# A change to a kernel

A Trainium2 kernel in Tile for eight cores. Each change is traced through the code before it is run; then its result is given, and at the end why.

## The inputs

From the reference program:

~~~python
kernel_name = 'mk_prb_d1_jaxref_r4_728603'
~~~

The reference program's inputs, by name, type and shape, before any split over the cores:

~~~text
L0_attn_x: bfloat16 [16, 1024, 256]
L0_attn_log_A: bfloat16 [256, 32]
L0_attn_B_w: bfloat16 [32, 256]
L0_attn_B_b: bfloat16 [32]
L0_attn_C_w: bfloat16 [32, 256]
L0_attn_C_b: bfloat16 [32]
L0_attn_D_skip: bfloat16 [256]
L0_attn_dt_w: bfloat16 [256, 256]
L0_attn_dt_b: bfloat16 [256]
L0_ffn_wg: bfloat16 [256, 8]
L0_ffn_w1: bfloat16 [8, 256, 1024]
L0_ffn_b1: bfloat16 [8, 1024]
L0_ffn_w2: bfloat16 [8, 1024, 256]
L0_ffn_b2: bfloat16 [8, 256]
~~~

## The kernel

This version passes the check below. Parts that the changes do not touch are left out, as marked.

~~~python
import numpy as np
import concourse.bass as bass
import concourse.tile as tile
from concourse import mybir
from concourse.kernels.custom_comms.mesh import tile_mesh_allgather_device
BF = mybir.dt.bfloat16
F32 = mybir.dt.float32
I32 = mybir.dt.int32
U32 = mybir.dt.uint32
ACTF = mybir.ActivationFunctionType
OP = mybir.AluOpType
AX = mybir.AxisListType
NCORE = 8
S = 1024
D = 256
NST = 32
E = 8
H = 1024
NT = 16
CAP = 4096
NSLOT_T = 39
NG = 4
GN = NST // NG
def input_shard_spec():
    return {"L0_attn_x": (("core_a", "core_b", "hbm"), None, None)}
def kernel(tc: tile.TileContext, ins: dict, outs: list) -> None:
    nc = tc.nc
    x = ins["L0_attn_x"]
    out = outs[0]
    groups = [list(range(NCORE))]
    eye = np.eye(128, dtype=np.float32)
    ident_d = nc.inline_tensor(eye, name="c_ident")
    upper_d = nc.inline_tensor(np.triu(np.ones((128, 128), np.float32), 1), name="c_upper")
    sel_d = nc.inline_tensor(
        np.kron(np.eye(8, dtype=np.float32), np.ones((1, 128), np.float32)), name="c_sel"
    )
    iota8_d = nc.inline_tensor(np.arange(8, dtype=np.float32)[None, :], name="c_iota8")
    iotaj_d = nc.inline_tensor(
        np.repeat(np.arange(40, dtype=np.float32), 8)[None, :], name="c_iotaj"
    )
    before_d = nc.inline_tensor(np.tril(np.ones((8, 8), np.float32), -1), name="c_before")
    from contextlib import ExitStack
    with ExitStack() as stk:
        cst = stk.enter_context(tc.tile_pool(name="cst", bufs=1))
        big = stk.enter_context(tc.tile_pool(name="big", bufs=1))
        tmp = stk.enter_context(tc.tile_pool(name="tmp", bufs=2))
        rep = stk.enter_context(tc.tile_pool(name="rep", bufs=GN + 2))
        lop = stk.enter_context(tc.tile_pool(name="lop", bufs=3))
        ysp = stk.enter_context(tc.tile_pool(name="ysp", bufs=2 * NG + 1))
        ffp = stk.enter_context(tc.tile_pool(name="ffp", bufs=2))
        dr = stk.enter_context(tc.tile_pool(name="dr", bufs=1, space=bass.MemoryType.DRAM))
        psU = stk.enter_context(tc.psum_pool(name="psU", bufs=2))
        psY = stk.enter_context(tc.psum_pool(name="psY", bufs=1))
        psM = stk.enter_context(tc.psum_pool(name="psM", bufs=2))
        def mtile(shape, dt=F32):
            return psM.tile(shape, dt, name="m", tag="m")
        nc.scalar.preload_act_table_set("natural_log_exp_and_others")
        x_sb = big.tile([128, NT, D], BF, name="x_sb")
        for s in range(2):
            for q in range(2):
                eng = nc.sync if q == 0 else nc.scalar
                lo = s * 8 + q * 4
                eng.dma_start(
                    out=x_sb[:, lo : lo + 4, :],
                    in_=x[s, q * 512 : (q + 1) * 512, :].rearrange("(i p) d -> p i d", p=128),
                )
        ident = cst.tile([128, 128], BF, name="ident")
        nc.gpsimd.dma_start(out=ident[:], in_=ident_d[:, :])
        upper = cst.tile([128, 128], BF, name="upper")
        nc.gpsimd.dma_start(out=upper[:], in_=upper_d[:, :])
        sel = cst.tile([128, 1024], BF, name="sel")
        nc.vector.memset(sel[:], 0.0)
        nc.gpsimd.dma_start(out=sel[0:8, :], in_=sel_d[:, :])
        iota8 = cst.tile([128, 8], F32, name="iota8")
        nc.sync.dma_start(out=iota8[:], in_=iota8_d[0:1, :].partition_broadcast(128).rearrange("p o e -> p (o e)"))
        iotaj = cst.tile([1, 40, 8], F32, name="iotaj")
        nc.sync.dma_start(out=iotaj[:], in_=iotaj_d[0:1, :].rearrange("o (j e) -> o j e", e=8))
        pid = nc.sync.partition_id()
        before = cst.tile([128, 8], F32, name="before")
        nc.sync.dma_start(
            out=before[:],
            in_=before_d[bass.ds(pid, 1), :].partition_broadcast(128).rearrange("p o e -> p (o e)"),
        )
        ones = cst.tile([128, 128], BF, name="ones")
        nc.vector.memset(ones[:], 1.0)
        dtw = tmp.tile([128, 2, D], BF, name="dtw", bufs=1)
        nc.scalar.dma_start(out=dtw[:], in_=ins["L0_attn_dt_w"][:, :].rearrange("(k p) d -> p k d", p=128))
        bcw = tmp.tile([64, D], BF, name="bcw", bufs=1)
        nc.scalar.dma_start(out=bcw[0:32, :], in_=ins["L0_attn_B_w"][:, :])
        nc.scalar.dma_start(out=bcw[32:64, :], in_=ins["L0_attn_C_w"][:, :])
        wg = cst.tile([128, 2, E], BF, name="wg")
        nc.sync.dma_start(out=wg[:], in_=ins["L0_ffn_wg"][:, :].rearrange("(k p) e -> p k e", p=128))
        dtb = cst.tile([128, 2], BF, name="dtb")
        nc.sync.dma_start(out=dtb[:], in_=ins["L0_attn_dt_b"][:].rearrange("(k p) -> p k", p=128))
        dsk = cst.tile([128, 2], BF, name="dsk")
        nc.sync.dma_start(out=dsk[:], in_=ins["L0_attn_D_skip"][:].rearrange("(k p) -> p k", p=128))
        cb = cst.tile([32, 1], BF, name="cb")
        nc.sync.dma_start(out=cb[:], in_=ins["L0_attn_C_b"][:].rearrange("(p o) -> p o", o=1))
        bb = cst.tile([128, NST], BF, name="bb")
        nc.sync.dma_start(
            out=bb[:],
            in_=ins["L0_attn_B_b"][:].rearrange("(o n) -> o n", o=1).partition_broadcast(128).rearrange("p o n -> p (o n)"),
        )
        logA = tmp.tile([128, 2, NST], BF, name="logA", bufs=1)
        nc.sync.dma_start(out=logA[:], in_=ins["L0_attn_log_A"][:, :].rearrange("(k p) n -> p k n", p=128))
        negA = cst.tile([128, 2, NST], F32, name="negA")
        nc.scalar.activation(negA[:], logA[:], ACTF.Exp)
        nc.vector.tensor_scalar(negA[:], negA[:], -1.0, None, OP.mult)
        dtb_f = cst.tile([128, 2], F32, name="dtb_f")
        nc.vector.tensor_copy(dtb_f[:], dtb[:])
        cb_f = cst.tile([32, 1], F32, name="cb_f")
        nc.vector.tensor_copy(cb_f[:], cb[:])
        eps = cst.tile([128, 1], F32, name="eps")
        nc.vector.memset(eps[:], 1e-5)
        wT = cst.tile([128, 2, D], BF, name="wT")
        bcT = cst.tile([128, 2, 64], BF, name="bcT")
        pt = mtile([128, 2, D], BF)
        for k in range(2):
            for m in range(2):
                nc.tensor.transpose(pt[:, k, m * 128 : (m + 1) * 128], dtw[:, m, k * 128 : (k + 1) * 128], ident[:])
        nc.scalar.copy(wT[:], pt[:])
        pt = mtile([128, 2, 64], BF)
        for k in range(2):
            nc.tensor.transpose(pt[:, k, :], bcw[:, k * 128 : (k + 1) * 128], ident[0:64, 0:64])
        nc.scalar.copy(bcT[:], pt[:])
        diagD = cst.tile([128, 2, 128], BF, name="diagD")
        dsk_f = cst.tile([128, 2], F32, name="dsk_f")
        nc.vector.tensor_copy(dsk_f[:], dsk[:])
        for k in range(2):
            nc.vector.tensor_scalar(diagD[:, k, :], ident[:], dsk_f[:, k : k + 1], None, OP.mult)
        mv = cst.tile([128, NT, 2], F32, name="mv")
        rstd = cst.tile([128, NT], F32, name="rstd")
        xn = big.tile([128, NT, D], BF, name="xn")
        xnT = big.tile([128, 2, NT * 128], BF, name="xnT")
        def stats(lo, hi):
            sts = []
            for i in range(lo, hi):
                st = tmp.tile([128, nc.vector.BN_STATS_DIM], F32, name="bnst", bufs=8)
                nc.vector.bn_stats(st[:], x_sb[:, i, :])
                sts.append(st)
            for i in range(lo, hi):
                nc.vector.bn_aggr(mv[:, i, :], sts[i - lo][:])
            lv = tmp.tile([128, 8], F32, name="lv")
            nc.scalar.activation(lv[:, 0 : hi - lo], mv[:, lo:hi, 1], ACTF.Ln, bias=eps[:])
            nc.scalar.activation(rstd[:, lo:hi], lv[:, 0 : hi - lo], ACTF.Exp, scale=-0.5)
        def normalise(lo, hi):
            for i in range(lo, hi):
                nc.vector.tensor_scalar(
                    xn[:, i, :], x_sb[:, i, :], mv[:, i, 0:1], rstd[:, i : i + 1], OP.subtract, OP.mult
                )
        def flip(dst, src, lo):
            p = mtile([128, 2, 512], BF)
            for k in range(2):
                for j in range(4):
                    nc.tensor.transpose(
                        p[:, k, j * 128 : (j + 1) * 128], src[:, lo + j, k * 128 : (k + 1) * 128], ident[:]
                    )
            nc.scalar.copy(dst[:, :, lo * 128 : (lo + 4) * 128], p[:])
        dt = big.tile([128, 2, NT * 128], F32, name="dt")
        wTok = big.tile([128, NT, D], BF, name="wTok")
        b_sb = big.tile([128, NT, NST], BF, name="b_sb")
        c_dram = [dr.tile([NST, S], BF, name="c_dram%d" % s) for s in range(2)]
        def proj_b(s, nb):
            pb = mtile([128, 4, NST])
            lo = s * 8 + nb * 4
            for j in range(4):
                for k in range(2):
                    nc.tensor.matmul(
                        pb[:, j, :],
                        lhsT=xnT[:, k, (lo + j) * 128 : (lo + j + 1) * 128],
                        rhs=bcT[:, k, 0:32],
                        start=k == 0,
                        stop=k == 1,
                    )
            nc.vector.tensor_tensor(
                b_sb[:, lo : lo + 4, :], pb[:], bb[:].unsqueeze(1).to_broadcast([128, 4, NST]), OP.add
            )
        def proj_c(s):
            c_sb = tmp.tile([32, 1024], BF, name="c_sb", bufs=1)
            for nb in range(2):
                pc = mtile([32, 512])
                for k in range(2):
                    nc.tensor.matmul(
                        pc[:],
                        lhsT=bcT[:, k, 32:64],
                        rhs=xnT[:, k, s * 1024 + nb * 512 : s * 1024 + (nb + 1) * 512],
                        start=k == 0,
                        stop=k == 1,
                    )
                nc.scalar.activation(
                    c_sb[:, nb * 512 : (nb + 1) * 512], pc[:], ACTF.Identity, bias=cb_f[:, 0:1]
                )
            nc.sync.dma_start(out=c_dram[s][:, :], in_=c_sb[:])
        def proj_dt(s, hf, nb):
            c0 = s * 1024 + nb * 512
            cols = slice(c0, c0 + 512)
            z = mtile([128, 512])
            for k in range(2):
                nc.tensor.matmul(
                    z[:], lhsT=wT[:, k, hf * 128 : (hf + 1) * 128], rhs=xnT[:, k, cols], start=k == 0, stop=k == 1
                )
            a = tmp.tile([128, 512], F32, name="sp_a")
            r = tmp.tile([128, 512], F32, name="sp_r")
            nc.scalar.activation(a[:], z[:], ACTF.Abs, bias=dtb_f[:, hf : hf + 1])
            if s == 0:
                nc.vector.tensor_scalar(r[:], z[:], dtb_f[:, hf : hf + 1], 0.0, OP.add, OP.max)
            else:
                nc.scalar.activation(r[:], z[:], ACTF.Relu, bias=dtb_f[:, hf : hf + 1])
            nc.scalar.activation(a[:], a[:], ACTF.Exp, scale=-1.0)
            nc.scalar.activation(a[:], a[:], ACTF.Ln, bias=1.0)
            eng = nc.vector if s == 0 else nc.gpsimd
            eng.tensor_tensor(dt[:, hf, cols], r[:], a[:], OP.add)
            w = tmp.tile([128, 512], BF, name="w")
            eng.tensor_tensor(w[:], dt[:, hf, cols], xnT[:, hf, cols], OP.mult)
            return w
        def proj_w(s, hf, nb, w):
            p = mtile([128, 4, 128], BF)
            for j in range(4):
                nc.tensor.transpose(p[:, j, :], w[:, j * 128 : (j + 1) * 128], ident[:])
            lo = s * 8 + nb * 4
            nc.scalar.copy(wTok[:, lo : lo + 4, hf * 128 : (hf + 1) * 128], p[:])
        y_parts = {}
        reps = {}
        cost = {"P": 0.0, "D": 0.0}
        def rep_load(s, n):
            nc.sync.dma_start(
                out=reps[s, n][0][:],
                in_=c_dram[s][n : n + 1, :].partition_broadcast(128).rearrange("p o t -> p (o t)"),
            )
        def rep_tiles(s, n, load=True):
            cr = rep.tile([128, 1024], BF, name="cr")
            dg = rep.tile([128, 8, 128], BF, name="dg")
            nc.gpsimd.affine_select(
                out=dg[:],
                in_=b_sb[:, s * 8 : (s + 1) * 8, n : n + 1].to_broadcast([128, 8, 128]),
                pattern=[[0, 8], [1, 128]],
                compare_op=OP.is_equal,
                fill=0.0,
                base=0,
                channel_multiplier=-1,
            )
            cost["P"] += 1.05
            reps[s, n] = cr, dg
            if load:
                rep_load(s, n)
        units = [
            (s, g, hf, g * GN + q)
            for s in range(2) for g in range(NG) for hf in range(2) for q in range(GN)
        ]
        NU = len(units)
        ab, uu, hh, hcs, ys_ps = {}, {}, {}, {}, {}
        def emit_a(i):
            s, g, hf, n = units[i]
            t = lop.tile([128, 1024], F32, name="ab", tag="abar", bufs=4)
            nc.scalar.activation(t[:], dt[:, hf, s * 1024 : (s + 1) * 1024], ACTF.Exp, scale=negA[:, hf, n : n + 1])
            ab[i] = t
        def emit_u(i):
            s, g, hf, n = units[i]
            u = psU.tile([128, 1024], F32, name="u", tag="u")
            dg = reps[s, n][1]
            for j in range(8):
                nc.tensor.matmul(
                    u[:, j * 128 : (j + 1) * 128],
                    lhsT=wTok[:, s * 8 + j, hf * 128 : (hf + 1) * 128],
                    rhs=dg[:, j, :],
                    start=True,
                    stop=True,
                )
            uu[i] = u
        def emit_s(i):
            h = lop.tile([128, 1024], BF, name="h", tag="h", bufs=4)
            nc.vector.tensor_tensor_scan(h[:], ab.pop(i)[:], uu.pop(i)[:], 0.0, OP.mult, OP.add)
            hh[i] = h
            cost["D"] += 2.19
        def emit_h(i, eng):
            s, g, hf, n = units[i]
            hc = lop.tile([128, 1024], BF, name="hc", tag="hc", bufs=4)
            eng.tensor_tensor(hc[:], hh.pop(i)[:], reps[s, n][0][:], OP.mult)
            hcs[i] = hc
        def emit_n(i):
            s, g, hf, n = units[i]
            q = n - g * GN
            if q == 0:
                ys_ps[0] = [psY.tile([128, 512], F32, name="y%d" % nb) for nb in range(2)]
            hc = hcs.pop(i)
            for nb in range(2):
                nc.tensor.matmul(
                    ys_ps[0][nb][:], lhsT=ident[:], rhs=hc[:, nb * 512 : (nb + 1) * 512],
                    start=q == 0, stop=q == GN - 1,
                )
            if q == GN - 1:
                ys = ysp.tile([128, 1024], BF, name="ys")
                for nb in range(2):
                    nc.scalar.copy(ys[:, nb * 512 : (nb + 1) * 512], ys_ps[0][nb][:])
                y_parts[s, hf, g] = ys
        gate = cst.tile([128, NT, 2], F32, name="gate")
        slot = cst.tile([128, NT, 2], I32, name="slot")
        te = cst.tile([1, 40], I32, name="te")
        xd = dr.tile([40 * 128, D], BF, name="xd")
        od = dr.tile([40 * 128, D], BF, name="od")
        R = {}
        sh = [128, NT, E]
        sh4 = [128, NT, 2, E]
        def r_tile(name, shape, dt_=F32):
            R[name] = tmp.tile(shape, dt_, name="r_" + name, bufs=1)
            return R[name]
        def router_0():
            zero = ffp.tile([128, 1024], BF, name="zero", tag="hT")
            nc.gpsimd.memset(zero[:], 0.0)
            nc.sync.dma_start(
                out=xd[:, :].rearrange("(a p b) d -> p a (b d)", p=128, b=4),
                in_=zero[:].unsqueeze(1).to_broadcast([128, 10, 1024]),
            )
            R["xT"] = big.tile([128, 2, NT * 128], BF, name="xT", tag="xT")
        def router_1():
# ... lines 316 to 335 left out
            cost["D"] += 0.9
        def router_2(lo):
            for j in range(lo, lo + 8):
                nc.vector.max(R["mx"][:, j, :], R["lg"][:, j, :])
            for j in range(lo, lo + 8):
                nc.vector.max_index(R["ix"][:, j, :], R["mx"][:, j, :], R["lg"][:, j, :])
            cost["D"] += 1.25
# ... lines 343 to 368 left out
        def router_4():
            tot, pre = R["tot"], R["pre"]
            cum = tot
            for lv, stp in enumerate((1, 2, 4, 8)):
                nx = tmp.tile([128, NT, 2 * E], F32, name="cum%d" % (lv % 2), tag="cum%d" % (lv % 2), bufs=1)
# ... lines 374 to 381 left out
            every = r_tile("every", [128, 8, 2 * E])
# ... lines 383 to 386 left out
        def router_5():
# ... lines 388 to 404 left out
            t2 = tmp.tile(sh4, F32, name="t2", tag="cum0", bufs=1)
# ... lines 406 to 417 left out
        scattered = []
        def scatter(j):
            for k in range(2):
                w = nc.gpsimd.indirect_dma_start(
                    out=xd[:, :],
                    out_offset=bass.IndirectOffsetOnAxis(ap=slot[:, j, k : k + 1].bitcast(U32), axis=0),
                    in_=xn[:, j, :],
                    in_offset=None,
                )
                tc.declare_no_dep(w.ins, group="scatter", reason="the slots of two scatters differ")
                tc.add_to_no_dep_group("scatter", w.ins)
                scattered.append(w)
            cost["P"] += 1.95
        def router_6():
# ... lines 432 to 446 left out
            nc.vector.tensor_tensor(gate[:, :, 0], den[:], loc[:, :, 0], OP.mult)
            nc.vector.tensor_tensor(ed[:], ed[:], den[:], OP.mult)
            nc.vector.tensor_tensor(gate[:, :, 1], ed[:], loc[:, :, 1], OP.mult)
            cost["D"] += 1.8
        w1, b1, w2, b2 = (ins["L0_ffn_" + k] for k in ("w1", "b1", "w2", "b2"))
        bias_t = [cst.tile([128, 128 + D], BF, name="bias%d" % k) for k in range(2)]
        for t in bias_t:
            nc.vector.memset(t[:], 0.0)
        row0 = cst.tile([128, 128], BF, name="row0")
        nc.vector.memset(row0[:], 0.0)
        nc.vector.memset(row0[0:1, :], 1.0)
        F = {}
        def ffn_load(j):
            ev = nc.sync.value_load(te[0:1, j : j + 1], min_val=0, max_val=7)
            w1s = ffp.tile([128, 2, H], BF, name="w1s")
            nc.sync.dma_start(out=w1s[:], in_=w1[bass.ds(ev, 1), :, :].rearrange("o (k p) h -> p (o k) h", p=128))
            w2s = ffp.tile([128, 8, D], BF, name="w2s")
            nc.sync.dma_start(out=w2s[:], in_=w2[bass.ds(ev, 1), :, :].rearrange("o (k p) d -> p (o k) d", p=128))
            bs = bias_t[j % 2]
            nc.sync.dma_start(out=bs[0:8, 0:128], in_=b1[bass.ds(ev, 1), :].rearrange("o (k p) -> (o k) p", p=128))
            nc.sync.dma_start(out=bs[0:1, 128:], in_=b2[bass.ds(ev, 1), :])
            xg = ffp.tile([128, D], BF, name="xg")
            rd = nc.sync.dma_start(out=xg[:], in_=xd[j * 128 : (j + 1) * 128, :])
            for w in scattered:
                tc.add_manual_dep(
                    rd.ins, w.ins.name,
                    mybir.DependencyInfo(mybir.DependencyClass.Sync, mybir.DependencyReason.DATA),
                    reason="rows of the slots",
                )
            F[j] = [w1s, w2s, bs, xg]
        def ffn_flip(j):
            xg = F[j][3]
            p = mtile([128, 2, 128], BF)
            for k in range(2):
                nc.tensor.transpose(p[:, k, :], xg[:, k * 128 : (k + 1) * 128], ident[:])
            xgT = ffp.tile([128, 2, 128], BF, name="xgT")
            nc.scalar.copy(xgT[:], p[:])
            hT = ffp.tile([128, 8, 128], BF, name="hT")
            F[j] += [xgT, hT]
        def ffn_up(j, q):
# ... lines 487 to 492 left out
            for c in range(4):
                for k in range(2):
                    nc.tensor.matmul(
# ... lines 496 to 498 left out
                        start=False,
                        stop=k == 1 and c == 3,
                        skip_group_check=True,
                    )
            nc.scalar.activation(hT[:, q * 4 : (q + 1) * 4, :], p[:], ACTF.Relu)
        def ffn_down(j):
            w1s, w2s, bs, xg, xgT, hT = F.pop(j)
            p = mtile([128, D])
            nc.tensor.matmul(p[:], lhsT=row0[:], rhs=bs[:, 128:], start=True, stop=False)
            for c in range(8):
                nc.tensor.matmul(p[:], lhsT=hT[:, c, :], rhs=w2s[:, c, :], start=False, stop=c == 7)
            o = ffp.tile([128, D], BF, name="o_sb")
            nc.scalar.copy(o[:], p[:])
            nc.sync.dma_start(out=od[j * 128 : (j + 1) * 128, :], in_=o[:])
        mine = [dr.tile([S, D], BF, name="mine%d" % s) for s in range(2)]
        every_out = [dr.tile([NCORE, S, D], BF, name="every_out%d" % s) for s in range(2)]
        of = {}
        gath = {}
        def gather(i):
            for k in range(2):
                go = ffp.tile([128, D], BF, name="go", bufs=6)
                nc.gpsimd.indirect_dma_start(
                    out=go[:],
                    out_offset=None,
                    in_=od[:, :],
                    in_offset=bass.IndirectOffsetOnAxis(ap=slot[:, i, k : k + 1].bitcast(U32), axis=0),
                )
                dgt = ffp.tile([128, 128], BF, name="dgt", bufs=6)
                nc.scalar.activation(dgt[:], ident[:], ACTF.Copy, scale=gate[:, i, k : k + 1])
                gath[i, k] = go, dgt
            cost["P"] += 1.95
        def stem(i):
            s, j = divmod(i, 8)
            if s not in of:
                if not of:
                    both = big.tile([128, 2, 8, D], BF, name="both", tag="xT")
                    of[0], of[1] = both[:, 0, :, :], both[:, 1, :, :]
            gs = range(NG) if s == 0 else range(NG - 1)
            p = mtile([128, D])
            nc.tensor.matmul(p[:], lhsT=ident[:], rhs=x_sb[:, i, :], start=True, stop=False, skip_group_check=True)
            for hf in range(2):
                nc.tensor.matmul(
                    p[:, hf * 128 : (hf + 1) * 128], lhsT=xnT[:, hf, i * 128 : (i + 1) * 128], rhs=diagD[:, hf, :],
                    start=False, stop=False, skip_group_check=True,
                )
            for hf in range(2):
                for g in gs:
                    nc.tensor.matmul(
                        p[:, hf * 128 : (hf + 1) * 128],
                        lhsT=y_parts[s, hf, g][:, j * 128 : (j + 1) * 128],
                        rhs=ident[:],
                        start=False, stop=hf == 1 and g == gs[-1], skip_group_check=True,
                    )
            nc.scalar.copy(of[s][:, j, :], p[:])
        def experts(i):
            s, j = divmod(i, 8)
            p = mtile([128, D])
            nc.tensor.matmul(p[:], lhsT=ident[:], rhs=of[s][:, j, :], start=True, stop=False, skip_group_check=True)
            for k in range(2):
                go, dgt = gath.pop((i, k))
                nc.tensor.matmul(p[:], lhsT=dgt[:], rhs=go[:], start=False, stop=k == 1, skip_group_check=True)
            nc.scalar.copy(of[s][:, j, :], p[:])
        def total_last(j, g):
            p = mtile([128, D])
            nc.tensor.matmul(p[:], lhsT=ident[:], rhs=of[1][:, j, :], start=True, stop=False, skip_group_check=True)
            for hf in range(2):
                nc.tensor.matmul(
                    p[:, hf * 128 : (hf + 1) * 128],
                    lhsT=y_parts[1, hf, g][:, j * 128 : (j + 1) * 128],
                    rhs=ident[:],
                    start=False, stop=hf == 1, skip_group_check=True,
                )
            nc.scalar.copy(of[1][:, j, :], p[:])
        def send(s):
            nc.sync.dma_start(out=mine[s][:, :].rearrange("(j p) d -> p j d", p=128), in_=of[s])
            tile_mesh_allgather_device(tc, every_out[s][:, :, :], mine[s][:, :], replica_groups=groups)
            nc.sync.dma_start(
                out=out[:, :, :].rearrange("(r s) t d -> s r t d", s=2)[s],
                in_=every_out[s][:, :, :],
            )
        ET = mybir.EngineType
        todo = {}
        def at(i, fn, *args):
            todo.setdefault(i, []).append((fn, args))
        R0 = 6
        F0 = 28
        ws = {}
        def dt0(nb):
            ws["h", nb] = proj_dt(0, 1, nb)
        def w0(nb):
            proj_w(0, 1, nb, ws.pop(("h", nb)))
        at(0, dt0, 0)
        at(1, w0, 0)
# ... lines 592 to 596 left out
        at(5, normalise, 12, 16)
        at(R0 + 1, flip, xnT, xn, 8)
        at(R0 + 2, flip, xnT, xn, 12)
        at(R0, router_0)
        for q in range(4):
            at(R0 + 1 + q, lambda q=q: flip(R["xT"], x_sb, q * 4))
        at(R0 + 5, router_1)
        at(R0 + 6, router_2, 0)
        at(R0 + 7, router_2, 8)
        at(R0 + 8, router_3)
        at(R0 + 9, router_4)
        at(R0 + 11, router_5)
        for j in range(NT):
            at(R0 + 12 + j // 2, scatter, j)
        at(R0 + 14, router_6)
        steps = R0 + 16
        for hf in range(2):
            for nb in range(2):
                def dt1(hf=hf, nb=nb):
                    ws[hf, nb] = proj_dt(1, hf, nb)
                    cost["P"] += 2.5
                at(steps, dt1)
                at(steps + 2, lambda hf=hf, nb=nb: proj_w(1, hf, nb, ws.pop((hf, nb))))
                steps += 4
        at(steps + 2, proj_b, 1, 0)
        at(steps + 3, proj_b, 1, 1)
        at(steps + 4, proj_c, 1)
        for j in range(NSLOT_T):
            f = F0 + 2 * j
            at(f - 2, ffn_load, j)
            at(f - 1, ffn_flip, j)
            at(f, ffn_up, j, 0)
            at(f, ffn_up, j, 1)
            at(f + 1, ffn_down, j)
        G0 = F0 + 2 * NSLOT_T + 2
        for j in range(NT):
            at(G0 + j, gather, j)
            at(67 + j if j < 8 else 114 + (j - 8) // 2, stem, j)
            at(G0 + j + 2, experts, j)
        at(G0 + 10, send, 0)
        with tc.manual_schedule(engines={ET.PE, ET.Activation, ET.DVE, ET.Pool}):
            stats(0, 4)
            normalise(0, 4)
            flip(xnT, xn, 0)
            stats(4, 8)
            w00 = proj_dt(0, 0, 0)
            normalise(4, 8)
            proj_b(0, 0)
            flip(xnT, xn, 4)
            proj_w(0, 0, 0, w00)
            w01 = proj_dt(0, 0, 1)
            proj_b(0, 1)
            proj_w(0, 0, 1, w01)
            for n in range(GN):
                rep_tiles(0, n, load=False)
            emit_a(0)
            emit_u(0)
            emit_a(1)
            proj_c(0)
            for n in range(GN):
                rep_load(0, n)
            emit_u(1)
            emit_a(2)
            cost["P"] = 4.0
            cost["D"] = 0.0
            late = []
            lag = []
            for i in range(NU):
                s, g, hf, n = units[i]
                emit_s(i)
                for fn in late:
                    fn()
                late = []
                if cost["P"] + 2.08 <= cost["D"] + 1.0:
                    emit_h(i, nc.gpsimd)
                    cost["P"] += 2.08
                else:
                    late.append(lambda i=i: emit_h(i, nc.vector))
                    cost["D"] += 0.61
                if i + 3 < NU:
                    emit_a(i + 3)
                if i >= 2:
                    emit_n(i - 2)
                if i + 2 < NU:
                    emit_u(i + 2)
                q = i % (2 * GN)
                nxt = i // (2 * GN) + 1
                if nxt < 2 * NG:
                    s2, g2 = divmod(nxt, NG)
                    if 5 <= q < 7:
                        rep_tiles(s2, g2 * GN + q - 5)
                    elif 9 <= q < 15:
                        rep_tiles(s2, g2 * GN + q - 7)
                for fn, args in todo.pop(i, []):
                    fn(*args)
            for fn in late:
# ... lines 693 to 695 left out
            for i in sorted(todo):
                for fn, args in todo[i]:
                    fn(*args)
            for j in range(8):
                total_last(j, NG - 1)
            send(1)
~~~

## The check

Each version is built for the chip and then run in the instruction-level simulator with its race detector on. The run must end, and the outputs must be finite and agree with the reference within bounds. A version can fail by a data race, a semaphore race, a deadlock, NaN or inf, wrong values, a read of memory that it has not written, or a refusal by the build. The simulator fills memory that was never written with NaN and refuses most reads of bytes that still belong to an earlier tile. Tile gives a tile its slot at its first write; tiles of one tag take their slots in the order in which the code first writes them, while other ready work may be reordered; a deadlock over slots is found when the kernel is built.

## Change 1, to the kernel above

~~~diff
--- before.py
+++ after.py
@@ -28,8 +28,6 @@
     x = ins["L0_attn_x"]
     out = outs[0]
     groups = [list(range(NCORE))]
-    eye = np.eye(128, dtype=np.float32)
-    ident_d = nc.inline_tensor(eye, name="c_ident")
     upper_d = nc.inline_tensor(np.triu(np.ones((128, 128), np.float32), 1), name="c_upper")
     sel_d = nc.inline_tensor(
         np.kron(np.eye(8, dtype=np.float32), np.ones((1, 128), np.float32)), name="c_sel"
@@ -64,8 +62,12 @@
                     out=x_sb[:, lo : lo + 4, :],
                     in_=x[s, q * 512 : (q + 1) * 512, :].rearrange("(i p) d -> p i d", p=128),
                 )
+        ones = cst.tile([128, 128], BF, name="ones")
+        nc.gpsimd.memset(ones[:], 1.0)
         ident = cst.tile([128, 128], BF, name="ident")
-        nc.gpsimd.dma_start(out=ident[:], in_=ident_d[:, :])
+        nc.gpsimd.affine_select(
+            out=ident[:], in_=ones[:], pattern=[[1, 128]], compare_op=OP.is_equal, fill=0.0, base=0, channel_multiplier=-1
+        )
         upper = cst.tile([128, 128], BF, name="upper")
         nc.gpsimd.dma_start(out=upper[:], in_=upper_d[:, :])
         sel = cst.tile([128, 1024], BF, name="sel")
@@ -81,8 +83,6 @@
             out=before[:],
             in_=before_d[bass.ds(pid, 1), :].partition_broadcast(128).rearrange("p o e -> p (o e)"),
         )
-        ones = cst.tile([128, 128], BF, name="ones")
-        nc.vector.memset(ones[:], 1.0)
         dtw = tmp.tile([128, 2, D], BF, name="dtw", bufs=1)
         nc.scalar.dma_start(out=dtw[:], in_=ins["L0_attn_dt_w"][:, :].rearrange("(k p) d -> p k d", p=128))
         bcw = tmp.tile([64, D], BF, name="bcw", bufs=1)
@@ -105,11 +105,11 @@
         nc.sync.dma_start(out=logA[:], in_=ins["L0_attn_log_A"][:, :].rearrange("(k p) n -> p k n", p=128))
         negA = cst.tile([128, 2, NST], F32, name="negA")
         nc.scalar.activation(negA[:], logA[:], ACTF.Exp)
-        nc.vector.tensor_scalar(negA[:], negA[:], -1.0, None, OP.mult)
+        nc.gpsimd.tensor_scalar(negA[:], negA[:], -1.0, None, OP.mult)
         dtb_f = cst.tile([128, 2], F32, name="dtb_f")
-        nc.vector.tensor_copy(dtb_f[:], dtb[:])
+        nc.gpsimd.tensor_copy(dtb_f[:], dtb[:])
         cb_f = cst.tile([32, 1], F32, name="cb_f")
-        nc.vector.tensor_copy(cb_f[:], cb[:])
+        nc.gpsimd.tensor_copy(cb_f[:], cb[:])
         eps = cst.tile([128, 1], F32, name="eps")
         nc.vector.memset(eps[:], 1e-5)
         wT = cst.tile([128, 2, D], BF, name="wT")
@@ -125,9 +125,9 @@
         nc.scalar.copy(bcT[:], pt[:])
         diagD = cst.tile([128, 2, 128], BF, name="diagD")
         dsk_f = cst.tile([128, 2], F32, name="dsk_f")
-        nc.vector.tensor_copy(dsk_f[:], dsk[:])
+        nc.gpsimd.tensor_copy(dsk_f[:], dsk[:])
         for k in range(2):
-            nc.vector.tensor_scalar(diagD[:, k, :], ident[:], dsk_f[:, k : k + 1], None, OP.mult)
+            nc.gpsimd.tensor_scalar(diagD[:, k, :], ident[:], dsk_f[:, k : k + 1], None, OP.mult)
         mv = cst.tile([128, NT, 2], F32, name="mv")
         rstd = cst.tile([128, NT], F32, name="rstd")
         xn = big.tile([128, NT, D], BF, name="xn")
@@ -191,9 +191,8 @@
                     c_sb[:, nb * 512 : (nb + 1) * 512], pc[:], ACTF.Identity, bias=cb_f[:, 0:1]
                 )
             nc.sync.dma_start(out=c_dram[s][:, :], in_=c_sb[:])
-        def proj_dt(s, hf, nb):
-            c0 = s * 1024 + nb * 512
-            cols = slice(c0, c0 + 512)
+        def dt_z(s, hf, nb, eng):
+            cols = slice(s * 1024 + nb * 512, s * 1024 + (nb + 1) * 512)
             z = mtile([128, 512])
             for k in range(2):
                 nc.tensor.matmul(
@@ -202,13 +201,15 @@
             a = tmp.tile([128, 512], F32, name="sp_a")
             r = tmp.tile([128, 512], F32, name="sp_r")
             nc.scalar.activation(a[:], z[:], ACTF.Abs, bias=dtb_f[:, hf : hf + 1])
-            if s == 0:
+            if eng is nc.vector:
                 nc.vector.tensor_scalar(r[:], z[:], dtb_f[:, hf : hf + 1], 0.0, OP.add, OP.max)
             else:
                 nc.scalar.activation(r[:], z[:], ACTF.Relu, bias=dtb_f[:, hf : hf + 1])
+            return a, r
+        def dt_f(s, hf, nb, eng, a, r):
+            cols = slice(s * 1024 + nb * 512, s * 1024 + (nb + 1) * 512)
             nc.scalar.activation(a[:], a[:], ACTF.Exp, scale=-1.0)
             nc.scalar.activation(a[:], a[:], ACTF.Ln, bias=1.0)
-            eng = nc.vector if s == 0 else nc.gpsimd
             eng.tensor_tensor(dt[:, hf, cols], r[:], a[:], OP.add)
             w = tmp.tile([128, 512], BF, name="w")
             eng.tensor_tensor(w[:], dt[:, hf, cols], xnT[:, hf, cols], OP.mult)
@@ -243,24 +244,34 @@
             reps[s, n] = cr, dg
             if load:
                 rep_load(s, n)
+        CUTS = ((0, 512), (512, 768), (768, 1024))
         units = [
-            (s, g, hf, g * GN + q)
+            (s, g, hf, g * GN + q, 0, 1024)
             for s in range(2) for g in range(NG) for hf in range(2) for q in range(GN)
-        ]
+        ][: -2 * GN]
+        NW = len(units)
+        ends = []
+        for lo, hi in CUTS:
+            units += [(1, NG - 1, hf, (NG - 1) * GN + q, lo, hi) for hf in range(2) for q in range(GN)]
+            ends.append(len(units) - 1)
         NU = len(units)
+        carry = cst.tile([128, 2 * GN], BF, name="carry")
+        y_last = {}
         ab, uu, hh, hcs, ys_ps = {}, {}, {}, {}, {}
         def emit_a(i):
-            s, g, hf, n = units[i]
+            s, g, hf, n, lo, hi = units[i]
             t = lop.tile([128, 1024], F32, name="ab", tag="abar", bufs=4)
-            nc.scalar.activation(t[:], dt[:, hf, s * 1024 : (s + 1) * 1024], ACTF.Exp, scale=negA[:, hf, n : n + 1])
+            nc.scalar.activation(
+                t[:, 0 : hi - lo], dt[:, hf, s * 1024 + lo : s * 1024 + hi], ACTF.Exp, scale=negA[:, hf, n : n + 1]
+            )
             ab[i] = t
         def emit_u(i):
-            s, g, hf, n = units[i]
+            s, g, hf, n, lo, hi = units[i]
             u = psU.tile([128, 1024], F32, name="u", tag="u")
             dg = reps[s, n][1]
-            for j in range(8):
+            for j in range(lo // 128, hi // 128):
                 nc.tensor.matmul(
-                    u[:, j * 128 : (j + 1) * 128],
+                    u[:, j * 128 - lo : (j + 1) * 128 - lo],
                     lhsT=wTok[:, s * 8 + j, hf * 128 : (hf + 1) * 128],
                     rhs=dg[:, j, :],
                     start=True,
@@ -268,31 +279,47 @@
                 )
             uu[i] = u
         def emit_s(i):
+            s, g, hf, n, lo, hi = units[i]
+            w = hi - lo
             h = lop.tile([128, 1024], BF, name="h", tag="h", bufs=4)
-            nc.vector.tensor_tensor_scan(h[:], ab.pop(i)[:], uu.pop(i)[:], 0.0, OP.mult, OP.add)
+            c = hf * GN + n % GN
+            nc.vector.tensor_tensor_scan(
+                h[:, 0:w], ab.pop(i)[:, 0:w], uu.pop(i)[:, 0:w],
+                0.0 if lo == 0 else carry[:, c : c + 1], OP.mult, OP.add,
+            )
+            if hi < 1024:
+                nc.vector.tensor_copy(carry[:, c : c + 1], h[:, w - 1 : w])
+                cost["D"] += 0.06
             hh[i] = h
-            cost["D"] += 2.19
+            cost["D"] += 0.06 + 2.133 * w / 1024
         def emit_h(i, eng):
-            s, g, hf, n = units[i]
+            s, g, hf, n, lo, hi = units[i]
+            w = hi - lo
             hc = lop.tile([128, 1024], BF, name="hc", tag="hc", bufs=4)
-            eng.tensor_tensor(hc[:], hh.pop(i)[:], reps[s, n][0][:], OP.mult)
+            eng.tensor_tensor(hc[:, 0:w], hh.pop(i)[:, 0:w], reps[s, n][0][:, lo:hi], OP.mult)
             hcs[i] = hc
         def emit_n(i):
-            s, g, hf, n = units[i]
+            s, g, hf, n, lo, hi = units[i]
             q = n - g * GN
+            w = hi - lo
+            blocks = [(b, min(b + 512, w)) for b in range(0, w, 512)]
             if q == 0:
-                ys_ps[0] = [psY.tile([128, 512], F32, name="y%d" % nb) for nb in range(2)]
+                ys_ps[0] = [psY.tile([128, 512], F32, name="y%d" % nb) for nb in range(len(blocks))]
             hc = hcs.pop(i)
-            for nb in range(2):
+            for nb, (b0, b1) in enumerate(blocks):
                 nc.tensor.matmul(
-                    ys_ps[0][nb][:], lhsT=ident[:], rhs=hc[:, nb * 512 : (nb + 1) * 512],
+                    ys_ps[0][nb][:, 0 : b1 - b0], lhsT=ident[:], rhs=hc[:, b0:b1],
                     start=q == 0, stop=q == GN - 1,
                 )
             if q == GN - 1:
                 ys = ysp.tile([128, 1024], BF, name="ys")
-                for nb in range(2):
-                    nc.scalar.copy(ys[:, nb * 512 : (nb + 1) * 512], ys_ps[0][nb][:])
-                y_parts[s, hf, g] = ys
+                for nb, (b0, b1) in enumerate(blocks):
+                    nc.scalar.copy(ys[:, b0:b1], ys_ps[0][nb][:, 0 : b1 - b0])
+                if w == 1024:
+                    y_parts[s, hf, g] = ys
+                else:
+                    for j in range(lo // 128, hi // 128):
+                        y_last[hf, j] = ys[:, j * 128 - lo : (j + 1) * 128 - lo]
         gate = cst.tile([128, NT, 2], F32, name="gate")
         slot = cst.tile([128, NT, 2], I32, name="slot")
         te = cst.tile([1, 40], I32, name="te")
@@ -458,10 +485,11 @@
         F = {}
         def ffn_load(j):
             ev = nc.sync.value_load(te[0:1, j : j + 1], min_val=0, max_val=7)
-            w1s = ffp.tile([128, 2, H], BF, name="w1s")
-            nc.sync.dma_start(out=w1s[:], in_=w1[bass.ds(ev, 1), :, :].rearrange("o (k p) h -> p (o k) h", p=128))
-            w2s = ffp.tile([128, 8, D], BF, name="w2s")
-            nc.sync.dma_start(out=w2s[:], in_=w2[bass.ds(ev, 1), :, :].rearrange("o (k p) d -> p (o k) d", p=128))
+            w12 = ffp.tile([128, 4096], BF, name="w12", tag="w12")
+            w1s = w12[:, 0:2048].rearrange("p (k h) -> p k h", k=2)
+            w2s = w12[:, 2048:4096].rearrange("p (k d) -> p k d", k=8)
+            nc.sync.dma_start(out=w1s, in_=w1[bass.ds(ev, 1), :, :].rearrange("o (k p) h -> p (o k) h", p=128))
+            nc.sync.dma_start(out=w2s, in_=w2[bass.ds(ev, 1), :, :].rearrange("o (k p) d -> p (o k) d", p=128))
             bs = bias_t[j % 2]
             nc.sync.dma_start(out=bs[0:8, 0:128], in_=b1[bass.ds(ev, 1), :].rearrange("o (k p) -> (o k) p", p=128))
             nc.sync.dma_start(out=bs[0:1, 128:], in_=b2[bass.ds(ev, 1), :])
@@ -510,8 +538,6 @@
             o = ffp.tile([128, D], BF, name="o_sb")
             nc.scalar.copy(o[:], p[:])
             nc.sync.dma_start(out=od[j * 128 : (j + 1) * 128, :], in_=o[:])
-        mine = [dr.tile([S, D], BF, name="mine%d" % s) for s in range(2)]
-        every_out = [dr.tile([NCORE, S, D], BF, name="every_out%d" % s) for s in range(2)]
         of = {}
         gath = {}
         def gather(i):
@@ -527,15 +553,16 @@
                 nc.scalar.activation(dgt[:], ident[:], ACTF.Copy, scale=gate[:, i, k : k + 1])
                 gath[i, k] = go, dgt
             cost["P"] += 1.95
-        def stem(i):
+        def begin():
+            both = big.tile([128, 2, 8, D], BF, name="both", tag="xT")
+            of[0], of[1] = both[:, 0, :, :], both[:, 1, :, :]
+        def stem(i, more):
             s, j = divmod(i, 8)
-            if s not in of:
-                if not of:
-                    both = big.tile([128, 2, 8, D], BF, name="both", tag="xT")
-                    of[0], of[1] = both[:, 0, :, :], both[:, 1, :, :]
             gs = range(NG) if s == 0 else range(NG - 1)
             p = mtile([128, D])
             nc.tensor.matmul(p[:], lhsT=ident[:], rhs=x_sb[:, i, :], start=True, stop=False, skip_group_check=True)
+            if more:
+                nc.tensor.matmul(p[:], lhsT=ident[:], rhs=of[s][:, j, :], start=False, stop=False, skip_group_check=True)
             for hf in range(2):
                 nc.tensor.matmul(
                     p[:, hf * 128 : (hf + 1) * 128], lhsT=xnT[:, hf, i * 128 : (i + 1) * 128], rhs=diagD[:, hf, :],
@@ -550,41 +577,46 @@
                         start=False, stop=hf == 1 and g == gs[-1], skip_group_check=True,
                     )
             nc.scalar.copy(of[s][:, j, :], p[:])
-        def experts(i):
+        def experts(i, more):
             s, j = divmod(i, 8)
             p = mtile([128, D])
-            nc.tensor.matmul(p[:], lhsT=ident[:], rhs=of[s][:, j, :], start=True, stop=False, skip_group_check=True)
+            if more:
+                nc.tensor.matmul(p[:], lhsT=ident[:], rhs=of[s][:, j, :], start=True, stop=False, skip_group_check=True)
             for k in range(2):
                 go, dgt = gath.pop((i, k))
-                nc.tensor.matmul(p[:], lhsT=dgt[:], rhs=go[:], start=False, stop=k == 1, skip_group_check=True)
+                nc.tensor.matmul(
+                    p[:], lhsT=dgt[:], rhs=go[:], start=k == 0 and not more, stop=k == 1, skip_group_check=True
+                )
             nc.scalar.copy(of[s][:, j, :], p[:])
-        def total_last(j, g):
+        def total_last(j):
             p = mtile([128, D])
             nc.tensor.matmul(p[:], lhsT=ident[:], rhs=of[1][:, j, :], start=True, stop=False, skip_group_check=True)
             for hf in range(2):
                 nc.tensor.matmul(
                     p[:, hf * 128 : (hf + 1) * 128],
-                    lhsT=y_parts[1, hf, g][:, j * 128 : (j + 1) * 128],
+                    lhsT=y_last[hf, j],
                     rhs=ident[:],
                     start=False, stop=hf == 1, skip_group_check=True,
                 )
             nc.scalar.copy(of[1][:, j, :], p[:])
-        def send(s):
-            nc.sync.dma_start(out=mine[s][:, :].rearrange("(j p) d -> p j d", p=128), in_=of[s])
-            tile_mesh_allgather_device(tc, every_out[s][:, :, :], mine[s][:, :], replica_groups=groups)
-            nc.sync.dma_start(
-                out=out[:, :, :].rearrange("(r s) t d -> s r t d", s=2)[s],
-                in_=every_out[s][:, :, :],
-            )
+        def send(s, pr):
+            every = ffp.tile([128, NCORE, 2 * D], BF, name="every", tag="w12")
+            tile_mesh_allgather_device(
+                tc, every[:], of[s][:, 2 * pr : 2 * pr + 2, :].rearrange("p j d -> p (j d)"),
+                "R p f -> S p R f", replica_groups=groups,
+            )
+            o4 = out[:, :, :].rearrange("(r s) (j p) d -> s j p r d", s=2, p=128)
+            for q in range(2):
+                nc.sync.dma_start(out=o4[s, 2 * pr + q], in_=every[:, :, q * D : (q + 1) * D])
         ET = mybir.EngineType
         todo = {}
         def at(i, fn, *args):
             todo.setdefault(i, []).append((fn, args))
         R0 = 6
-        F0 = 28
+        F0 = R0 + 28
         ws = {}
         def dt0(nb):
-            ws["h", nb] = proj_dt(0, 1, nb)
+            ws["h", nb] = dt_f(0, 1, nb, nc.vector, *dt_z(0, 1, nb, nc.vector))
         def w0(nb):
             proj_w(0, 1, nb, ws.pop(("h", nb)))
         at(0, dt0, 0)
@@ -607,49 +639,61 @@
         at(R0 + 9, router_4)
         at(R0 + 11, router_5)
         for j in range(NT):
-            at(R0 + 12 + j // 2, scatter, j)
+            at(R0 + 12 + (j * 4) // 5, scatter, j)
         at(R0 + 14, router_6)
-        steps = R0 + 16
+        steps = F0 - 3
         for hf in range(2):
             for nb in range(2):
                 def dt1(hf=hf, nb=nb):
-                    ws[hf, nb] = proj_dt(1, hf, nb)
+                    ws[hf, nb] = dt_f(1, hf, nb, nc.gpsimd, *dt_z(1, hf, nb, nc.gpsimd))
                     cost["P"] += 2.5
                 at(steps, dt1)
-                at(steps + 2, lambda hf=hf, nb=nb: proj_w(1, hf, nb, ws.pop((hf, nb))))
+                at(steps + 4, lambda hf=hf, nb=nb: proj_w(1, hf, nb, ws.pop((hf, nb))))
                 steps += 4
         at(steps + 2, proj_b, 1, 0)
         at(steps + 3, proj_b, 1, 1)
-        at(steps + 4, proj_c, 1)
+        at(steps + 3, proj_c, 1)
         for j in range(NSLOT_T):
-            f = F0 + 2 * j
+            f = F0 + (3 * j) // 2
             at(f - 2, ffn_load, j)
             at(f - 1, ffn_flip, j)
             at(f, ffn_up, j, 0)
             at(f, ffn_up, j, 1)
             at(f + 1, ffn_down, j)
-        G0 = F0 + 2 * NSLOT_T + 2
+        G0 = F0 + (3 * NSLOT_T) // 2 + 3
+        at(66, begin)
+        for j in range(8):
+            at(67 + j, stem, j, False)
         for j in range(NT):
             at(G0 + j, gather, j)
-            at(67 + j if j < 8 else 114 + (j - 8) // 2, stem, j)
-            at(G0 + j + 2, experts, j)
-        at(G0 + 10, send, 0)
+            at(G0 + j + 3, experts, j, j < 8)
+        for pr in range(4):
+            at(G0 + 8 + 3 * pr, send, 0, pr)
+        for j in range(8):
+            at(115 + j, stem, 8 + j, True)
+        for (lo, hi), e in zip(CUTS, ends):
+            for j in range(lo // 128, hi // 128):
+                at(e + 3, total_last, j)
+            for pr in range(lo // 256, hi // 256):
+                at(e + 3, send, 1, pr)
         with tc.manual_schedule(engines={ET.PE, ET.Activation, ET.DVE, ET.Pool}):
+            V = nc.vector
             stats(0, 4)
             normalise(0, 4)
             flip(xnT, xn, 0)
             stats(4, 8)
-            w00 = proj_dt(0, 0, 0)
             normalise(4, 8)
+            w00 = dt_f(0, 0, 0, V, *dt_z(0, 0, 0, V))
+            flip(xnT, xn, 4)
             proj_b(0, 0)
-            flip(xnT, xn, 4)
             proj_w(0, 0, 0, w00)
-            w01 = proj_dt(0, 0, 1)
+            z01 = dt_z(0, 0, 1, V)
             proj_b(0, 1)
-            proj_w(0, 0, 1, w01)
+            w01 = dt_f(0, 0, 1, V, *z01)
             for n in range(GN):
                 rep_tiles(0, n, load=False)
             emit_a(0)
+            proj_w(0, 0, 1, w01)
             emit_u(0)
             emit_a(1)
             proj_c(0)
@@ -662,17 +706,17 @@
             late = []
             lag = []
             for i in range(NU):
-                s, g, hf, n = units[i]
+                w = (units[i][5] - units[i][4]) / 1024
                 emit_s(i)
                 for fn in late:
                     fn()
                 late = []
-                if cost["P"] + 2.08 <= cost["D"] + 1.0:
+                if cost["P"] + 2.08 * w <= cost["D"] + 1.0:
                     emit_h(i, nc.gpsimd)
-                    cost["P"] += 2.08
+                    cost["P"] += 0.07 + 2.01 * w
                 else:
                     late.append(lambda i=i: emit_h(i, nc.vector))
-                    cost["D"] += 0.61
+                    cost["D"] += 0.07 + 0.54 * w
                 if i + 3 < NU:
                     emit_a(i + 3)
                 if i >= 2:
@@ -696,6 +740,3 @@
             for i in sorted(todo):
                 for fn, args in todo[i]:
                     fn(*args)
-            for j in range(8):
-                total_last(j, NG - 1)
-            send(1)
~~~

### Trace

1. Hunks in order.
 - `ident_d` goes; `ones` is set on Pool, `ident` built by `affine_select`.
 - `negA`, `dtb_f`, `cb_f`, `dsk_f`, `diagD` move to Pool.
 - `proj_dt` splits into `dt_z`/`dt_f` (tags `m`, `sp_a`, `sp_r`, `w`).
 - `units` gain `lo, hi`; the last group is cut three ways; new `carry` [128,16] BF and `y_last`.
 - `emit_a/u/s/h/n` use widths (tags `abar`, `u`, `h`, `hc`, `y0/y1`, `ys`).
 - `w1s`, `w2s` become halves of `w12`.
 - DRAM `mine`, `every_out` go; `begin`, `stem(more)`, `experts(more)` come.
 - `send(s, pr)` gathers into SBUF `every`, tag `w12`.
 - Steps move: F0, scatters, dt1, FFN, gathers, stems, sends; start-up order and cost constants change.

2. Constants. GN = 32//4 = 8, so there are 2*4*2*8 = 128 old units. Dropping 16 gives NW = 112; three cuts add 48, so NU = 160 and `ends` = 127, 143, 159. `rep` has 10 slots.

3. `ident`: Pool evaluates j - p with `base=0, channel_multiplier=-1`; equality keeps 1.0, the rest takes fill 0.0. That is the identity. `ones` is written just above it, on the same partitions. `diagD` reads `ident` and `dsk_f` from SBUF with a [128,1] scalar, and none of the moved operands is in PSUM, which the Trainium skill's GPSIMD page forbids. Tile adds the waits.

4. Start-up: does every consumer follow its producer? `flip(xnT, xn, 0)` precedes `dt_z(0,0,0)`, which reads columns 0..511; `flip(..., 4)` precedes `dt_z(0,0,1)` and `proj_b(0,1)`. `rep_tiles` reads `b_sb` blocks 0..7 after both `proj_b`. `emit_u(0)` follows `proj_w(0,0,1,w01)`. z01 holds one `m` slot until its Abs and tensor_scalar, both traced before the next `mtile`. The order stands.

5. Later dt: steps = 34-3 = 31, so dt1 runs at 31, 35, 39, 43 and proj_w at 35, 39, 43, 47. At 35, `proj_w` was registered first, so it pops its `w` before the next is made. proj_b runs at 49 and 50, proj_c at 50. The first `rep_tiles(1, 0)` is at i = 53 (48+5), `emit_a(64)` at 61, `emit_u(64)` at 62. All producers are earlier.

6. Scan cuts. Unit 112: lo 0, hi 512, initial 0.0, then carry column 0 = h[:, 511]. Unit 128 (512..768) reads column 0 and then overwrites it with h[:, 255]; unit 144 (768..1024) reads it and copies nothing. Column c = hf*8 + n%8 covers 0..15, each written before its first read. The scan has one PSUM tensor, one SBUF tensor and one SBUF pointer scalar; the skill's VectorE page lets a [P,1] operand be bf16. Same-engine read-after-write needs a semaphore, which Tile tracks on `carry`. Rounding the state to bf16 twice costs a relative error of about 2^-9 each time, no more than the already-bf16 `h`.

7. Widths in `emit_u`: for 512..768, j = 4, 5 land in u columns 0..255; for 768..1024, j = 6, 7 likewise. The scan reads 0:256, so no unwritten PSUM column is read. `emit_n`: one block, only `y0`, start at q = 0. `b1` there is local, so the bias `b1` of `ffn_load` is untouched.

8. `ys` slots: bufs = 9; tile t is first written at step 8t+9. Tile 9 (step 81) needs tile 0, last read by stem 7 at 74. Tile 17 (step 145) needs tile 8, last read by stem 15 at 122. Tile 19 likewise finds a free slot. Tile 13 is written at 113, before the first s = 1 stem at 115. No cycle over `ys`.

9. `y_last`: cut 0 finishes at step 129 (emit_n(127)), total_last j 0..3 at 130. Cut 1 finishes at 145, used at 146. Cut 2 is used at 162, after the loop. Its last emit_n calls lie in the omitted lines of the tail, which the change leaves alone.

10. `rep`: do the cuts outlive their `cr`/`dg`? `nxt < 8` stops new tiles at i = 111, so the eight of the last group stay in their ten slots to the end.

11. FFN: f = 34 + 3j//2: 34, 35, 37, 38, ..., 91 for j = 38. Last scatter: 18 + 60//5 = 30, before `ffn_load(0)` at 32, so `scattered` is complete. Suspicion: does load j+2 overwrite `bias_t[j % 2]` or the `w12` slot before `ffn_down(j)`? Since f(j+2) = f(j)+3, that load sits at f(j)+1, the same step as down(j). Down(j) was registered in iteration j, the load two iterations later, so down comes first: correct values, no slot cycle. The omitted part of ffn_up runs at f(j), earlier still.

12. `go`/`dgt`: six slots hold three j. `gather(3)` falls at step 98 with `experts(0)`; experts(0) was inserted at j = 0 and runs first. The last experts runs at 113, inside the loop.

13. Sums: for i < 8, stem writes `of`, experts adds. For i >= 8, experts (106..113) starts with k == 0, then stem (115..122) adds `of`; each slice is written before it is read. `begin` at 66 only names the tile; `xT` was last used by the router. Matmuls into one bank use a single start per group.

14. `send`: `every` is 8*512*2 = 8192 bytes, equal to `w12`'s 4096*2; two slots replace 4096+4096 doubled, so space is unchanged. The source is [128,512] contiguous; `o4[s, 2*pr+q]` is [128,8,256], matching `every[:, :, q*D:(q+1)*D]`, with token (j p) as in the load of `x_sb`. Sends at 103, 106, 109, 112 follow experts 1, 3, 5, 7 (99..105).

15. Could a peer write `every` while its slot still holds weights or an unsent send? The slot waits for `ffn_down` and for the two output DMAs of two sends earlier, and Tile's collectives carry ready signals that peers wait for. The helper's body is not printed, and the Trainium skill does not say how its signals are counted. All cores issue sends in one order and each dependency is earlier in that order, so no cycle between cores appears.

16. Weighing. Cuts, carry, slot reuse and same-step orders all close on printed lines. The riskiest new access is the remote write into `every` in `w12` slots; `tag="w12"` plus the helper's ready signals order it after the last readers. No printed line yields a failure, so the forecast is a pass, with the residue on the helper's SBUF form.

Verdict before the run: it passes the check (chance of passing: 76 in 100).

### Result

The version passed the check.

## Why change 1 passed

A near version produced NaN or inf:

~~~text
concourse.bass_interp.WorkerFailure: Worker process crashed during simulation: 1 (exit code 1), 2 (exit code 1), 3 (exit code 1), 4 (exit code 1), 5 (exit code 1), 6 (exit code 1), 7 (exit code 1), 8 (exit code 1)
Worker 1 raised bass_rust.NonfiniteError: c_dram1_200 has 131072 nan elements, 100%
(The other workers' errors are in this exception's `raised`, and on stderr.)
~~~

From that version to this one:

~~~diff
--- before.py
+++ after.py
@@ -539,6 +539,4 @@
             nc.scalar.copy(o[:], p[:])
             nc.sync.dma_start(out=od[j * 128 : (j + 1) * 128, :], in_=o[:])
-        mine = [dr.tile([S, D], BF, name="mine%d" % s) for s in range(2)]
-        every_out = [dr.tile([NCORE, S, D], BF, name="every_out%d" % s) for s in range(2)]
         of = {}
         gath = {}
@@ -644,5 +642,5 @@
             at(R0 + 12 + (j * 4) // 5, scatter, j)
         at(R0 + 14, router_6)
-        steps = F0 + 1
+        steps = F0 - 3
         for hf in range(2):
             for nb in range(2):
@@ -655,5 +653,5 @@
         at(steps + 2, proj_b, 1, 0)
         at(steps + 3, proj_b, 1, 1)
-        at(steps + 4, proj_c, 1)
+        at(steps + 3, proj_c, 1)
         for j in range(NSLOT_T):
             f = F0 + (3 * j) // 2
~~~

The easiest place to break is the order in which the second sequence's projections and their first readers are written. Tile can make a read wait only for writes traced before it. At unit 53 (`nxt` = 4, `q` = 5) the loop calls `rep_tiles(1, 0)`, which reads `b_sb` and, through `rep_load`, `c_dram[1]`. The `todo` entries of a step run after that call.

With `steps = F0 - 3` = 31, four additions of 4 leave `steps` at 47. `proj_b` falls at 49 and 50 and `proj_c` at 50, so every byte is written before 53.

In the near version `steps = F0 + 1` = 35 ends at 51. `proj_b` falls at 53 and 54, `proj_c` at 55. The loads at 53 and 54 therefore precede the write of `c_dram[1]` in the code, and nothing makes them wait. The message names `c_dram1_200` with 131072 NaN elements, all of them. `c_dram[1]` holds 32*1024 = 32768; 131072 = 128*1024 is one row broadcast to 128 partitions, the `rep_load` view.

`b_sb` was read too early there as well (from the code; the message names only `c_dram1_200`). The later start of the dt work decides. Moving `proj_c` to `steps + 3` is spare: 47 + 4 = 51 would also precede 53 (not run).

On a chip. No chip run of this version is shown, and a pass in the simulator leaves that open.

The trace in hindsight. The forecast was right. Step 5 decided it: dt1 at 31 to 43, `proj_b` at 49 and 50, `proj_c` at 50, first `rep_tiles(1, 0)` at 53; all recount. Step 5 closed the place where the near version broke, but left unsaid that the margin is three steps and that `rep_tiles` runs ahead of that step's `todo` entries. Step 16 picked the remote write into `every` as riskiest. The run settles step 15's doubt for the simulator only, since the helper's body is not printed. Step 13's claim that `xT` was last used by the router rests partly on the left-out `router_1`, and step 9's tail and step 11's `ffn_up` on left-out lines.

To carry over. When a change shifts the steps of a hand-ordered schedule, compare each producer's step with the first reader's, including which of the two the loop body calls first within one step. A read written before its producer gets no wait in Tile.
